# A change to a kernel

A Trainium2 kernel in raw Bass. Each change is traced through the code before it is run; then its result is given, and at the end why.

## The kernel

This version passes the check below. Parts that the changes do not touch are left out, as marked.

~~~python
import concourse.bass as bass
from concourse import mybir
from contextlib import ExitStack
F32 = mybir.dt.float32
BF16 = mybir.dt.bfloat16
I32 = mybir.dt.int32
U32 = mybir.dt.uint32
ALU = mybir.AluOpType
ACT = mybir.ActivationFunctionType
X = mybir.AxisListType.X
P = 128
LN_EPS = 1e-5
BANK = 512
class Count:
    def __init__(self, sem):
        self.sem, self.base, self.n, self.per, self.rounds, self.it = sem, 0, 0, 0, 0, None
# ... lines 17 to 20 left out
        self.base, self.n, self.it, self.per, self.rounds = self.base + self.n, 0, it, per, rounds
    def leave(self):
        assert self.n == self.per, (self.sem, self.n, self.per)
        self.base, self.n, self.it = self.base + self.per * self.rounds, 0, None
# ... lines 25 to 27 left out
def build(nc, h, w_lr_t, att, wf_t, ln_gamma, ln_beta, w_gate_up, w_down, w_qkv_t, qk_bias, v_bias,
          w_out_t, out_bias, distance_decay, wg_t, bg, w_gate_t, w_up_t, w_down_t, out, stage=99, dbg=None):
    TOK, D = h.shape
    NT = TOK // P
    NB = NT // 2
    S = 2 * P
    H0, HD0 = 8, 16
    H1, HD1 = 16, 8
    FI = w_down.shape[1]
    BLK = 16
    NE = wg_t.shape[1]
    HID = w_gate_t.shape[2]
    HC = HID // P
    ctx = ExitStack()
    with ctx:
        def sb(name, shape, dt=F32):
            return ctx.enter_context(nc.sbuf_tensor(name, shape, dt))
        def sem(name):
            return ctx.enter_context(nc.semaphore(name))
        bank = [ctx.enter_context(nc.psum_tensor(f"bank{i}", [P, BANK], F32)) for i in range(8)]
        x = sb("x", [P, NT * D])
        y = sb("y", [P, (NT + 4) * D])
        ident = sb("ident", [P, P])
# ... lines 51 to 58 stand in the diff
        wdm = sb("wdm", [P, NE * HID])
        wqkv = sb("wqkv", [P, 3 * D])
# ... lines 61 to 63 left out
        ob = sb("ob", [P, D])
        wgt = sb("wgt", [P, NE])
        bgb = sb("bgb", [P, NE])
        dd = sb("dd", [P, 1])
        decay = sb("decay", [P, 2 * S])
# ... lines 69 to 74 stand in the diff
        def sbp(name, shape, dt=F32):
            return until_l1.enter_context(nc.sbuf_tensor(name, shape, dt))
        ones = sbp("ones", [P, P])
        stats = sbp("stats", [P, NT * 6])
        mean = sbp("mean", [P, NT])
# ... lines 80 to 87 stand in the diff
            done.mark(dve.tensor_tensor(ln_a[:, :], st6[:, :, 1], st6[:, :, 4], ALU.add))
            done.mark(dve.tensor_tensor(ln_b[:, :], st6[:, :, 1], st6[:, :, 4], ALU.subtract))
# ... lines 90 to 94 left out
            dve.scalar_tensor_tensor(ln_a[:, :], rstd[:, :], 1.0 / D, ln_b[:, :], ALU.mult,
                                     ALU.add).then_inc(var_ready, 1)
# ... lines 97 to 115 left out
        DC = -(-FI // P)
        DR = FI - (DC - 1) * P
# ... lines 118 to 141 left out
        def fp4_steps(dve, done, src, amax, scale, inv, t1, t2, dst, nblk, last=None):
# ... lines 143 to 306 left out
        CH = min(P, NB * H0)
# ... lines 308 to 520 left out
        with nc.Block() as block:
            @block.vector
            def _(dve):
# ... lines 524 to 543 left out
                def stage_b(r):
                    for j in range(FU):
                        dve.wait_ge(silu_ready, r * FU + j + 1)
                        for k in range(2):
                            ins = dve.tensor_tensor(hq[j][:, k * FI:(k + 1) * FI], sg[j][:, k * FI:(k + 1) * FI],
# ... lines 549 to 554 left out
                def stage_c(r):
                    for j in range(FU):
# ... lines 557 to 559 left out
                        for k in range(2):
                            ins = dve.tensor_tensor(v[:, k, :], v[:, k, :], bank[4 * j + 2 * k][:, DC * P:DC * P + D], ALU.add)
# ... lines 562 to 564 left out
                    for j in range(FU):
                        n = r * FU + j
                        for k in range(2):
                            ins = dve.bn_stats(stats[:, bass.ds((n * 2 + k) * 6, 6)], x[:, bass.ds((n * 2 + k) * D, D)])
# ... lines 569 to 588 left out
            def _(pool):
# ... lines 590 to 599 left out
                def hidden(r):
                    for j in range(FU):
                        fp4_finish(pool, r * FU + j, hq[j][:, :], HB, q1[j], q2[j], qs[j], fh_added, fh_sub, fh_quant)
# ... lines 603 to 608 left out
            def _(act):
                def tokens(r, first=False):
                    if not first:
                        act.wait_ge(ly_added, r * FU)
                    for j in range(FU):
                        for k in range(2):
                            t = (r * FU + j) * 2 + k
                            ins = act.activation(ly[j][:, k * D:(k + 1) * D], y[:, bass.ds(t * D, D)], ACT.Identity,
                                                 bias=mr2[:, bass.ds(t, 1)], scale=rstd2[:, bass.ds(t, 1)])
                        ins.then_inc(ly_ready, 1)
                    for j in range(FU):
                        act.wait_ge(xqT_ready, r * FU + j + 1)
                        for k in range(2):
                            ins = act.activation(xqT[j][:, k * P:(k + 1) * P], bank[4 * j + 2 * k][:, 0:P], ACT.Copy)
                        ins.then_inc(xqT_copied, 1)
                    for j in range(FU):
                        act.wait_ge(gu_ready, r * FU + j + 1)
                        for k in range(2):
                            ins = act.activation(sg[j][:, k * FI:(k + 1) * FI], bank[4 * j + 2 * k][:, 0:FI], ACT.Silu)
                        ins.then_inc(silu_ready, 1)
                def hidden(r):
                    for j in range(FU):
                        act.wait_ge(hqT_ready, r * FU + j + 1)
                        for k in range(2):
                            b = bank[4 * j + 2 * k]
                            o = k * DC * P
                            act.activation(hqT[j][:, o:o + (DC - 1) * P], b[:, 0:(DC - 1) * P], ACT.Copy)
                            ins = act.activation(hqT[j][0:DR, o + (DC - 1) * P:o + DC * P], b[0:DR, (DC - 1) * P:DC * P], ACT.Copy)
                        ins.then_inc(hqT_copied, 1)
# ... lines 638 to 645 left out
            def _(pe):
# ... lines 647 to 665 left out
                def hidden(r, last=False):
                    if not last:
                        pe.wait_ge(silu_ready, (r + 2) * FU)
                    for j in range(FU):
                        pe.wait_ge(fh_quant, r * FU + j + 1)
                        for k in range(2):
                            for c in range(DC):
                                m = P if c < DC - 1 else DR
                                mm = pe.transpose(bank[4 * j + 2 * k][0:m, c * P:(c + 1) * P],
                                                  hq[j][:, k * FI + c * P:k * FI + c * P + m], ident[:, :])
                        mm.then_inc(hqT_ready, 1)
                    for j in range(FU):
                        pe.wait_ge(hqT_copied, r * FU + j + 1)
                        for k in range(2):
                            for c in range(DC):
                                m = P if c < DC - 1 else DR
                                o = (k * DC + c) * P
                                mm = pe.matmul(bank[4 * j + 2 * k][:, DC * P:DC * P + D], hqT[j][0:m, o:o + P],
                                               wdn[0:m, c * D:(c + 1) * D], start=(c == 0), stop=(c == DC - 1))
                        mm.then_inc(ffn_ready, 1)
# ... lines 686 to 692 left out
        if stage == 2:
# ... lines 694 to 699 left out
            l0.close()
# ... lines 701 to 707 stand in the diff
        def sbr(name, shape, dt=F32):
            return rt.enter_context(nc.sbuf_tensor(name, shape, dt))
# ... lines 710 to 716 stand in the diff
        rev = sbr("rev", [P, NE])
        ebase_i = sbr("ebase_i", [P, NE], I32)
# ... lines 719 to 724 left out
        cnt = sbr("cnt", [P, NE])
        cnt_i = sbr("cnt_i", [P, NE], I32)
# ... lines 727 to 733 stand in the diff
        slotf = sbr("slotf", [P, NT])
        dist_i = sbr("dist_i", [P, 2 * S], I32)
        dist = sbr("dist", [P, 2 * S])
# ... lines 737 to 743 stand in the diff
            @block.sync
            def _(sp):
                for dst, src in ((wqkv[:, :], w_qkv_t), (wo[:, :], w_out_t), (qkb[:, :], qk_bias),
# ... lines 747 to 749 left out
                    sp.dma_start(dst, src).then_inc(w1_loaded[0], 16)
                for dst, src in ((wgm, w_gate_t), (wum, w_up_t), (wdm, w_down_t)):
# ... lines 752 to 758 stand in the diff
            def _(pool):
                pool.iota(revi[:, :], [[-1, NE]], base=NE, channel_multiplier=0).then_inc(iotas, 1)
                pool.iota(part_i[:, :], [[0, 1]], base=0, channel_multiplier=1).then_inc(iotas, 1)
# ... lines 762 to 783 stand in the diff
                    for j in range(RU):
# ... lines 785 to 787 left out
                act.activation(decay[:, :], dist[:, :], ACT.Exp, scale=-1.0).then_inc(dec_exp, 1)
# ... lines 789 to 791 left out
            def _(pe):
                pe.wait_ge(w1_loaded[0], 128)
# ... lines 794 to 813 left out
            def _(dve):
# ... lines 815 to 820 left out
                dve.sem_inc(lg_done, 1)
                with dve.Fori(0, RDS) as it:
                    for j in range(RU):
                        n = it * RU + j
                        norm_tiles(dve, n * 2, xnR_in[j])
                        norm_tiles(dve, n * 2, y[:, bass.ds(n * S, S)]).then_inc(rx_ready, 1)
                    for j in range(RU):
                        n = it * RU + j
                        dve.wait_ge(lg_ready, n + 1)
                        dve.tensor_tensor(by_e(lg[:, bass.ds(n * 2 * NE, 2 * NE)]), by_e(bank[4 + j][:, 0:2 * NE]),
                                          over_t(bgb[:, :], 2), ALU.add).then_inc(lg_done, 1)
                c = rt_c
                def then(*ins):
# ... lines 834 to 840 stand in the diff
                dve.wait_ge(w1_loaded[0], 128)
# ... lines 842 to 846 left out
                dve.wait_ge(lg_done, NB + 1)
# ... lines 848 to 885 left out
                then(dve.tensor_tensor(padrow[:, :], cnt[:, :], ebase[:, :], ALU.add),
                     dve.tensor_scalar(tl[:, :], cnt[:, :], float(P - 1), None, ALU.add))
                then(dve.tensor_scalar(padrow[:, :], padrow[:, :], part[:, 0:1], None, ALU.add),
# ... lines 889 to 895 stand in the diff
                    then(dve.tensor_copy(dst[:, 0:s], src[:, 0:s]),
                         dve.tensor_tensor(dst[:, s:NE], src[:, s:NE], src[:, 0:NE - s], ALU.add))
# ... lines 898 to 919 left out
        if stage == 25:
            dsem = sem("dsem")
            dbg2 = sb("dbg2", [P, D])
            with nc.Block() as block:
                @block.vector
                def _(dve):
                    dve.memset(dbg2[:, :], 0.0).then_inc(dsem, 1)
                    dve.wait_ge(dsem, 1)
                    dve.tensor_copy(dbg2[:, 0:min(D, 2 * TT)], table[:, 0:min(D, 2 * TT)]).then_inc(dsem, 1)
# ... lines 929 to 933 left out
            return
# ... lines 935 to 945 stand in the diff
                return n * NM + BEFORE.index(op)
            return MISC_OPS.index(op) + (3 if isinstance(n, int) and n == 0 and op in MISC_OPS[:3] else n * NM)
# ... lines 948 to 951 left out
        ma = ExitStack()
# ... lines 953 to 958 stand in the diff
        qst = [sbm(f"qst{j}", [KZ, H1 * S], BF16) for j in range(2)]
        kst = [sbm(f"kst{j}", [KZ, H1 * S], BF16) for j in range(2)]
        va = [sbm(f"va{j}", [P, 2 * H1 * VW]) for j in range(2)]
        sc = [sbm(f"sc{j}", [P, BANK]) for j in range(4)]
        pt = [sbm(f"pt{j}", [P, BANK]) for j in range(2 * HG)]
        rmx = sbm("rmx", [P, 4 * QT])
# ... lines 965 to 975 stand in the diff
        misc_full, misc_free = sem("m_misc_full"), sem("m_misc_free")
        gu_full, tanh_done, h_done = sem("m_gu"), sem("m_tanh"), sem("m_h")
        hT_full, hT_copied, yx_full, yx_copied = sem("m_hT"), sem("m_hT_copied"), sem("m_yx"), sem("m_yx_copied")
        dve_passed, pool_passed, sp_passed = sem("m_dve_passed"), sem("m_pool_passed"), sem("m_sp_passed")
        h_half, qk_ready = sem("m_h_half"), sem("m_qk_ready")
# ... lines 981 to 1002 stand in the diff
                def load_rows(i, t):
                    row = sp.value_load(table[0:1, bass.ds(t, 1)], min_val=0, max_val=DUMMY)
                    sp.dma_start(xr[i][:, :], x_rows[bass.ds(row, P), :]).then_inc(x_in[i], 16)
                def store_rows(i, t):
                    sp.dma_start(y_rows[bass.ds(t * P, P), :], yx[i][:, 0:D]).then_inc(y_out[i], 16)
                def stack(k, j):
                    sp.wait_ge(parts_done, k + 1)
                    sp.sem_inc(sp_passed, 1)
                    sp.dma_start(parts_dram[j].rearrange("p a s n -> p (a s n)"), qkp[:, :]).then_inc(parts_out, 16)
                    sp.wait_ge(parts_out, (k + 1) * 16)
                    sp.sem_inc(sp_passed, 1)
                    for r, (a, b) in enumerate(PAIRS):
                        for s, dst, part in ((0, qst[j], a), (1, kst[j], b)):
# ... lines 1016 to 1046 stand in the diff
                def op_prepare(op, j):
                    if op == "nT":
# ... lines 1049 to 1054 left out
                    else:
                        for k in range(2):
# ... lines 1057 to 1067 stand in the diff
                        for c in range(HC):
                            mm = pe.transpose(G_BANK[:, c * P:(c + 1) * P], hh[:, c * P:(c + 1) * P], ident[:, :])
                        mm.then_inc(hT_full, 1)
                    else:
                        pe.wait_ge(hT_copied, t + 1)
# ... lines 1073 to 1082 stand in the diff
                    pe.wait_ge(subbed, n * UNITS + s - LAG + 1 + EARLY)
                    pe.wait_ge(exped, n * UNITS + s - LAG - 1 + EARLY)
# ... lines 1085 to 1089 left out
                def values(m, g, j):
                    pe.wait_ge(exped, m * UNITS + (g + 1) * HG + EARLY)
# ... lines 1092 to 1099 left out
                def out_op(n, op):
                    pe.wait_ge(misc_free, use(n, op))
                    if op[:2] == "oT":
                        i = int(op[2:])
                        pe.wait_ge(ot_done, (n - (op in BEFORE)) * NHG + i + 2)
                    for k in range(QT):
                        if op[:2] == "oT":
                            mm = pe.transpose(misc[:, k * P:(k + 1) * P], ot[i % 2][:, k * P:(k + 1) * P], ident[:, :])
                        elif op == "aT":
                            mm = pe.transpose(misc[:, k * P:(k + 1) * P], at[:, k * D:(k + 1) * D], ident[:, :])
                        else:
# ... lines 1111 to 1117 stand in the diff
                    for s in range(UNITS):
                        pe.wait_ge(scored_max, n * UNITS + s - 1 + EARLY)
                        for i in range(QT):
                            mm = pe.matmul(S_BANK[s % 2][:, i * S:(i + 1) * S], qst[j][:, s * S + i * P:s * S + (i + 1) * P],
                                           kst[j][:, s * S:(s + 1) * S], start=True, stop=True)
# ... lines 1123 to 1128 stand in the diff
                        for op in SLOT_OPS.get(s, []):
                            if op in ("nT", "qk", "v"):
                                pe.wait_ge(misc_free, use(n, op))
# ... lines 1132 to 1145 stand in the diff
                for m, op in enumerate(("nT", "qk", "v")):
                    if m:
                        pe.wait_ge(misc_free, m)
# ... lines 1149 to 1157 stand in the diff
                    g = groups(NB, s, PV)
                    if g and s < PV:
                        values(g[0], g[1], (NB - 1) % 2)
# ... lines 1161 to 1170 stand in the diff
                    dst = {"nT": nT, "aT": atT}[op]
                    act.wait_ge(misc_full, m + 1)
                    act.activation(dst[:, :], misc[:, 0:S], ACT.Copy).then_inc(misc_free, 1)
                def split_a(k):
# ... lines 1175 to 1177 left out
                    act.activation(qkp[:, 0:2 * S], qk[:, :], ACT.Copy).then_inc(part1, 1)
                def split_b(k):
                    act.wait_ge(rest1, k + 1)
                    act.activation(qkp[:, 2 * S:4 * S], qk[:, :], ACT.Copy).then_inc(part2, 1)
                def tanh(t):
                    act.wait_ge(gu_full, t + 1)
                    act.activation(hh[:, :], G_BANK[:, :], ACT.Tanh, scale=0.5).then_inc(tanh_done, 1)
                def hidden_T(t):
                    act.wait_ge(hT_full, t + 1)
                    act.activation(hT[:, :], G_BANK[:, :], ACT.Copy).then_inc(hT_copied, 1)
                def exp(n, s):
                    u = (s - LAG) % UNITS
# ... lines 1190 to 1195 stand in the diff
                        if not (isinstance(m, int) and m == 0):
                            act.wait_ge(misc_full, use(m, "oT3") + 1 if g else m * NM)
# ... lines 1198 to 1231 stand in the diff
                    g = groups(NB, s, PV + 1)
                    if g and s < PV + 1:
# ... lines 1234 to 1242 stand in the diff
                    dve.wait_ge(misc_full, m + 1)
                    if not (isinstance(k, int) and k == 0):
                        dve.wait_ge(parts_done, k)
                    dve.tensor_tensor(qk[:, :].rearrange("p (s n) -> p s n", s=2), misc[:, :].rearrange("p (s n) -> p s n", s=2),
                                      qkb[:, :].unsqueeze(2).broadcast_to((P, 2, S)), ALU.add).then_inc(misc_free, 1)
                    dve.wait_ge(misc_free, m + 1)
                    dve.sem_inc(qk_ready, 1)
                def v_out(j, m):
                    dve.wait_ge(misc_full, m + 1)
                    for c in range(2):
                        ins = dve.tensor_tensor(va3(j)[:, c, :, 0:HD1], misc[:, c * D:(c + 1) * D].rearrange("p (h w) -> p h w", w=HD1),
                                                vb[:, :].rearrange("p (h w) -> p h w", w=HD1), ALU.add)
                    ins.then_inc(misc_free, 1)
                def norm_next(n):
                    dve.tensor_copy(nin[:, :], y[:, bass.ds(n * S, S)]).then_inc(n_copied, 1)
                def hidden(t):
                    dve.wait_ge(tanh_done, t + 1)
# ... lines 1260 to 1269 stand in the diff
                    dve.wait_ge(misc_full, u + 1)
                    dve.reciprocal(z, o[:, :, :, HD1]).then_inc(rz_done, 1)
# ... lines 1272 to 1275 left out
                def add_attention(m, u):
                    dve.wait_ge(misc_full, u + 1)
                    dve.wait_ge(ob_added, m + 1)
                    dve.tensor_tensor(x[:, bass.ds(m * S, S)], x[:, bass.ds(m * S, S)], misc[:, 0:S],
                                      ALU.add).then_inc(misc_free, 1)
                def out_op(n, op):
                    if op[:2] == "oT":
# ... lines 1283 to 1289 stand in the diff
                            m = n if s else n - 1
                            if first and (s == 0 or op in BEFORE):
                                continue
                            if op == "qk":
# ... lines 1294 to 1302 stand in the diff
                        dve.sem_inc(dve_passed, 1)
                        for i in range(QT):
                            q = (s % 4) * QT + i
                            ins = dve.tensor_tensor_reduce(sc[s % 4][:, i * S:(i + 1) * S], S_BANK[s % 2][:, i * S:(i + 1) * S],
# ... lines 1307 to 1317 stand in the diff
                dve.wait_ge(va_ones, 2)
                for j in range(2):
                    dve.memset(va3(j)[:, :, :, HD1:HD1 + 1], 1.0).then_inc(va_ones, 1)
                norm_next(0)
# ... lines 1322 to 1370 stand in the diff
        g1 = [fin.enter_context(nc.sbuf_tensor(f"g1_{i}", [P, D], F32)) for i in range(GB)]
# ... lines 1372 to 1374 left out
        with nc.Block() as block:
            @block.gpsimd
            def _(pool):
                for t in range(NT):
                    if t >= GB:
                        pool.wait_ge(added2, t - GB + 1)
                    for g, s in ((g1, back1), (g2, back2)):
                        pool.indirect_dma_start(g[t % GB][:, :], None, y_rows[:, :],
                                                bass.IndirectOffsetOnAxis(ap=s[:, t:t + 1], axis=0)).then_inc(gathered[t % GB], 16)
# ... lines 1384 to 1430 left out
def kernel(**inputs):
# ... lines 1432 to 1438 left out
    for name in _INS:
        a = _np.ascontiguousarray(laid[name])
        arrays[f"in_{name}_dram"] = a
        args.append(nc.dram_tensor(f"in_{name}_dram", a.shape, _mybir.dt.from_np(a.dtype), kind="ExternalInput").ap())
# ... lines 1443 to 1447 left out
~~~

## The check

Each version is built for the chip and then run in the instruction-level simulator with its race detector on. The run must end, and the outputs must be finite and agree with the reference within bounds. A version can fail by a data race, a semaphore race, a deadlock, NaN or inf, wrong values, a read of memory that it has not written, or a refusal by the build. The simulator fills memory that was never written with NaN and refuses most reads of bytes that still belong to an earlier tile.

## Change 1, to the kernel above

~~~diff
--- before.py
+++ after.py
@@ -51,8 +51,12 @@
         eps = sb("eps", [P, 1])
         RG = TOK + P
         TILES = (2 * TOK + NE * (P - 1)) // P
-        TAIL = -(-(TILES - 4 * NB) // 4)
-        TT = 4 * (NB + TAIL)
+        TPB = 5
+        MB = -(-TILES // TPB)
+        MB += 1 - MB % 2
+        FREE = NB - MB
+        assert FREE > 0 and FREE % 2 == 1
+        TT = TPB * (MB + 1)
         DUMMY = NE * RG
         wgm = sb("wgm", [P, NE * HID])
         wum = sb("wum", [P, NE * HID])
@@ -69,6 +73,9 @@
         w1 = sb("w1", [P, NT])
         w2 = sb("w2", [P, NT])
         table = sb("table", [P, 2 * TT], I32)
+        slot1 = sb("slot1", [P, NT], U32)
+        slot2 = sb("slot2", [P, NT], U32)
+        padrow_i = sb("padrow_i", [P, NE], U32)
         back1 = sb("back1", [P, NT], U32)
         back2 = sb("back2", [P, NT], U32)
         until_l1 = ExitStack()
@@ -80,8 +87,6 @@
         rstd = sbp("rstd", [P, NT])
         ln_a = sbp("ln_a", [P, NT])
         ln_b = sbp("ln_b", [P, NT])
-        slot1 = sbp("slot1", [P, NT], U32)
-        slot2 = sbp("slot2", [P, NT], U32)
         st6 = stats[:, :].rearrange("p (t s) -> p t s", s=6)
         def ln_finish(dve, done, var_ready, std_ready, n, mean=mean, rstd=rstd):
             dve.wait_ge(done.sem, done.value())
@@ -701,7 +706,7 @@
             return
         l0.close()
         x_rows = nc.dram_tensor("moe_x_rows", [DUMMY + P, D], F32).ap()
-        y_rows = nc.dram_tensor("moe_y_rows", [TT * P, D], F32).ap()
+        y_rows = nc.dram_tensor("moe_y_rows", [TPB * MB * P, D], F32).ap()
         parts_dram = nc.dram_tensor("qk_parts", [2, D, 3, 2, S], BF16).ap()
         w1_loaded = [sem(f"l1_loaded{i}") for i in range(2)]
         rt = ExitStack()
@@ -710,7 +715,7 @@
         xnR = [sbr(f"xnR{j}", [P, S]) for j in range(RU)]
         xnR_in = [sbr(f"xnR_in{j}", [P, S]) for j in range(RU)]
         tri = sbr("tri", [P, P])
-        zero_tile = sbr("zero_tile", [P, D])
+        zero_tile = y[:, NT * D:(NT + 1) * D]
         NL = NT * NE
         lg, lg2, oh1, oh2, u_, pre, cumA, cumB = (sbr(f"rt{i}", [P, NL]) for i in range(8))
         revi = sbr("revi", [P, NE], I32)
@@ -727,7 +732,6 @@
         tl = sbr("tl", [P, NE])
         ctA, ctB = sbr("ctA", [P, NE]), sbr("ctB", [P, NE])
         padrow = sbr("padrow", [P, NE])
-        padrow_i = sbr("padrow_i", [P, NE], U32)
         past = sbr("past", [P, TT * NE])
         past2 = sbr("past2", [P, TT * NE])
         et, first, trow, tcol = (sbr(f"tt{i}", [P, TT]) for i in range(4))
@@ -737,7 +741,7 @@
         iotas, tri_ready, zeroed = sem("iotas"), sem("tri_ready"), sem("zeroed")
         rx_ready, rxT_ready, rxT_copied, lg_ready = sem("r_x_ready"), sem("r_xT_ready"), sem("r_xT_copied"), sem("r_lg_ready")
         lg_done, dec_exp, gate_exp = sem("r_lg_done"), sem("dec_exp"), sem("gate_exp")
-        ranks_ready, route_done, scattered, pads_done = sem("ranks_ready"), sem("route_done"), sem("scattered"), sem("pads_done")
+        ranks_ready = sem("ranks_ready")
         rt_c = Count(sem("route_dve"))
         DIST_AT, MASK_AT, GAP_AT = 9, 21, 22
         with nc.Block() as block:
@@ -752,7 +756,7 @@
                     flat = src.rearrange("p e n -> p (e n)") if len(src.shape) == 3 else src.rearrange("p e c n -> p (e c n)")
                     sp.dma_start(dst[:, :], flat).then_inc(w1_loaded[1], 16)
                 sp.wait_ge(zeroed, 1)
-                sp.dma_start(x_rows[DUMMY:DUMMY + P, :], zero_tile[:, :]).then_inc(w1_loaded[1], 16)
+                sp.dma_start(x_rows[DUMMY:DUMMY + P, :], zero_tile).then_inc(w1_loaded[1], 16)
                 sp.wait_ge(w1_loaded[0], 128)
                 sp.wait_ge(w1_loaded[1], 64)
             @block.gpsimd
@@ -762,22 +766,11 @@
                 pool.iota(tno_i[:, :], [[1, TT]], base=0, channel_multiplier=0).then_inc(iotas, 1)
                 pool.iota(ebase_i[:, :], [[1, NE]], base=0, channel_multiplier=0).then_inc(iotas, 1)
                 pool.iota(dist_i[:, :], [[P, 2], [-1, S]], base=0, channel_multiplier=1).then_inc(iotas, 1)
-                pool.memset(zero_tile[:, :], 0.0).then_inc(zeroed, 1)
-                pool.memset(y[:, NT * D:(NT + 4) * D], 0.0).then_inc(iotas, 1)
+                pool.memset(y[:, NT * D:(NT + 4) * D], 0.0).then_inc(zeroed, 1)
                 pool.memset(tri[:, :], 1.0).then_inc(iotas, 1)
-                pool.wait_ge(iotas, 7)
+                pool.wait_ge(iotas, 6)
                 pool.affine_select(out=tri[:, :], in_=tri[:, :], compare_op=ALU.is_gt, fill=0.0, base=0,
                                    pattern=[[1, P]], channel_multiplier=-1).then_inc(tri_ready, 1)
-                pool.wait_ge(route_done, 1)
-                for t in range(NT):
-                    for s in (slot1, slot2):
-                        pool.indirect_dma_start(x_rows[:, :], bass.IndirectOffsetOnAxis(ap=s[:, t:t + 1], axis=0),
-                                                y[:, t * D:(t + 1) * D], None).then_inc(scattered, 16)
-                for e in range(NE):
-                    pool.indirect_dma_start(x_rows[:, :], bass.IndirectOffsetOnAxis(ap=padrow_i[:, e:e + 1], axis=0),
-                                            zero_tile[:, :], None).then_inc(pads_done, 16)
-                pool.wait_ge(scattered, 32 * NT)
-                pool.wait_ge(pads_done, 16 * NE)
             @block.scalar
             def _(act):
                 with act.Fori(0, RDS) as it:
@@ -834,7 +827,7 @@
                     for i in ins:
                         c.mark(i)
                     dve.wait_ge(c.sem, c.value())
-                dve.wait_ge(iotas, 7)
+                dve.wait_ge(iotas, 6)
                 then(dve.tensor_copy(rev[:, :], revi[:, :]), dve.tensor_copy(part[:, :], part_i[:, :]),
                      dve.tensor_copy(tno[:, :], tno_i[:, :]), dve.tensor_copy(ebase[:, :], ebase_i[:, :]),
                      dve.tensor_copy(dist[:, :], dist_i[:, :]))
@@ -889,7 +882,6 @@
                      dve.tensor_copy(cnt_i[:, :], tl[:, :]))
                 then(dve.tensor_copy(padrow_i[:, :], padrow[:, :]),
                      dve.tensor_scalar(cnt_i[:, :], cnt_i[:, :], P.bit_length() - 1, None, ALU.logical_shift_right))
-                dve.sem_inc(route_done, 1)
                 then(dve.tensor_copy(tl[:, :], cnt_i[:, :]))
                 src, dst, s = tl, ctA, 1
                 while s < NE:
@@ -935,11 +927,13 @@
         UNITS, QT, HG = H1, 2, 4
         NHG = H1 // HG
         LAG, PV = 2, 6
-        SLOT_OPS = {0: ["nT", "gu0"], 1: ["qk"], 2: ["hT0", "v"], 3: ["yx0", "oT3"], 4: ["aT", "gu1"], 5: ["pr"],
-                    6: ["hT1"], 7: ["yx1", "oT0"], 8: ["gu2"], 10: ["hT2"], 11: ["yx2", "oT1"], 12: ["gu3"],
-                    14: ["hT3"], 15: ["yx3", "oT2"]}
+        SLOT_OPS = {0: ["nT"], 1: ["qk"], 2: ["v"], 3: ["oT3"], 4: ["aT"], 5: ["pr"], 7: ["oT0"], 11: ["oT1"], 15: ["oT2"]}
+        TILE_OPS = {}
+        for i in range(TPB):
+            for op, s in (("yx", 3 * i + 3), ("hT", 3 * i + 2), ("gu", 3 * i)):
+                TILE_OPS.setdefault(s, []).append((op, i))
         BEFORE = ("oT3", "aT", "pr")
-        MISC_OPS = [op for s in range(UNITS) for op in SLOT_OPS.get(s, []) if op[:2] not in ("gu", "hT", "yx")]
+        MISC_OPS = [op for s in range(UNITS) for op in SLOT_OPS.get(s, [])]
         NM = len(MISC_OPS)
         def use(n, op):
             if isinstance(n, int) and n == NB:
@@ -953,6 +947,7 @@
         def sbm(name, shape, dt=F32):
             return ma.enter_context(nc.sbuf_tensor(name, shape, dt))
         nT = sbm("nT", [P, S])
+        atT = nT
         nin = sbm("nin", [P, S])
         qk = sbm("qk", [P, 2 * S])
         qkp = sbm("qkp", [P, 3 * 2 * S], BF16)
@@ -965,11 +960,10 @@
         ot = [sbm(f"ot{j}", [P, S]) for j in range(2)]
         rz = sbm("rz", [P, QT * HG])
         at = sbm("at", [P, QT * D])
-        atT = sbm("atT", [P, QT * D])
-        xr = [sbm(f"xr{i}", [P, D]) for i in range(4)]
+        xr = [sbm(f"xr{i}", [P, D]) for i in range(TPB)]
         hh = sbm("hh", [P, HID])
         hT = sbm("hT", [P, HID])
-        yx = [sbm(f"yx{i}", [P, 2 * D]) for i in range(4)]
+        yx = [sbm(f"yx{i}", [P, 2 * D]) for i in range(TPB)]
         S_BANK, T_BANK, G_BANK, U_BANK, misc, O_BANK = bank[0:2], bank[2:4], bank[4], bank[5], bank[6], bank[7]
         scores, scored_max, subbed = sem("m_scores"), sem("m_scored_max"), sem("m_subtracted")
         turned, exped, pv = sem("m_turned"), sem("m_exp"), sem("m_pv")
@@ -981,22 +975,29 @@
         rz_done, ob_added = sem("m_rz"), sem("m_ob_added")
         part1, rest1, part2, parts_done = sem("m_part1"), sem("m_rest1"), sem("m_part2"), sem("m_parts")
         parts_out, stacked, n_copied = sem("m_parts_out"), sem("m_stacked"), sem("m_n_copied")
-        x_in, y_out = [sem(f"m_x_in{i}") for i in range(4)], [sem(f"m_y_out{i}") for i in range(4)]
+        x_in, y_out = [sem(f"m_x_in{i}") for i in range(TPB)], [sem(f"m_y_out{i}") for i in range(TPB)]
+        scattered = sem("m_scattered")
         va_ones, ot_done, stack_zeroed = sem("m_va_ones"), sem("m_ot"), sem("m_stack_zeroed")
         EARLY = 4
-        NITM = NB // 2 - 1
         AFTER = PV - 1 + 2
         def va3(j):
             return va[j][:, :].rearrange("p (c h w) -> p c h w", c=2, w=VW)
         def groups(n, s, at_slot):
             k = s - at_slot + (UNITS if s < at_slot else 0)
             return ((n if s >= at_slot else n - 1), k // HG) if k % HG == 0 else None
-        def batches(eng, body):
-            for j in range(2):
-                body(j, j)
-            with eng.Fori(0, NITM) as it:
+        def batches(eng, body, between):
+            body(0, 0, False)
+            if FREE > 1:
+                with eng.Fori(0, (FREE - 1) // 2) as it:
+                    for j in range(2):
+                        body(it * 2 + 1 + j, 1 - j, False)
+            between()
+            body(FREE, FREE % 2, True)
+            with eng.Fori(0, (MB - 1) // 2) as it:
                 for j in range(2):
-                    body(it * 2 + 2 + j, j)
+                    body(it * 2 + FREE + 1 + j, (FREE + 1 + j) % 2, True)
+        def tile(n, i):
+            return (n - FREE) * TPB + i
         with nc.Block() as block:
             @block.sync
             def _(sp):
@@ -1016,31 +1017,31 @@
                             sp.dma_start(dst[r * HD1:(r + 1) * HD1, :].rearrange("d (h n) -> d h n", n=S),
                                          parts_dram[j].rearrange("(h d) a s n -> a s d h n", d=HD1)[part, s])\
                               .then_inc(stacked, 16)
-                def body(n, j):
+                def body(n, j, tiles):
                     sp.wait_ge(scores, n * UNITS + 1)
                     sp.sem_inc(sp_passed, 1)
                     stack(n + 1, 1 - j)
-                    for i in range(4):
-                        sp.wait_ge(yx_full, n * 4 + i + 1)
-                        sp.sem_inc(sp_passed, 1)
-                        load_rows(i, n * 4 + 4 + i)
-                        sp.wait_ge(yx_copied, n * 4 + i + 2)
-                        sp.sem_inc(sp_passed, 1)
-                        store_rows(i, n * 4 + i)
-                for i in range(4):
+                    if tiles:
+                        for i in range(TPB):
+                            t = tile(n, i)
+                            sp.wait_ge(yx_full, t + 1)
+                            sp.sem_inc(sp_passed, 1)
+                            load_rows(i, t + TPB)
+                            sp.wait_ge(yx_copied, t + 2)
+                            sp.sem_inc(sp_passed, 1)
+                            store_rows(i, t)
+                def first_tiles():
+                    sp.wait_ge(scattered, (2 * NT + NE) * 16)
+                    for i in range(TPB):
+                        load_rows(i, i)
+                for i in range(TPB):
                     sp.sem_inc(y_out[i], 16)
-                    load_rows(i, i)
                 sp.wait_ge(stack_zeroed, 4)
                 stack(0, 0)
-                batches(sp, body)
-                for t in range(4 * NB, TT):
-                    if t + 4 < TT:
-                        sp.wait_ge(yx_full, t + 1)
-                        load_rows(t % 4, t + 4)
-                    sp.wait_ge(yx_copied, t + 2)
-                    store_rows(t % 4, t)
-                for i in range(4):
-                    sp.wait_ge(y_out[i], TT // 4 * 16 + 16)
+                batches(sp, body, first_tiles)
+                for i in range(TPB):
+                    sp.wait_ge(y_out[i], MB * 16 + 16)
+                    sp.wait_ge(x_in[i], (MB + 1) * 16)
                 sp.wait_ge(stacked, (NB + 1) * 16 * 2 * len(PAIRS))
             @block.tensor
             def _(pe):
@@ -1057,11 +1058,12 @@
                             mm = pe.matmul(misc[:, k * D:(k + 1) * D], nT[:, k * P:(k + 1) * P], wqkv[:, 2 * D:3 * D],
                                            start=True, stop=True)
                     mm.then_inc(misc_full, 1)
-                def op_expert(op, i, t, col, more=True):
+                def op_expert(op, i, n, col):
+                    t = tile(n, i)
                     if op == "gu":
                         pe.wait_ge(yx_copied, t + 1)
                         for b, w in ((G_BANK, wgm), (U_BANK, wum)):
-                            mm = pe.matmul(b[:, :], yx[(i - 1) % 4][:, D:2 * D], w[:, bass.ds(col, HID)], start=True, stop=True)
+                            mm = pe.matmul(b[:, :], yx[(i - 1) % TPB][:, D:2 * D], w[:, bass.ds(col, HID)], start=True, stop=True)
                         mm.then_inc(gu_full, 1)
                     elif op == "hT":
                         pe.wait_ge(h_done, t + 1)
@@ -1073,10 +1075,8 @@
                         for c in range(HC):
                             mm = pe.matmul(U_BANK[:, 0:D], hT[:, c * P:(c + 1) * P], wdm[:, bass.ds(col + c * D, D)],
                                            start=(c == 0), stop=(c == HC - 1))
-                        if more:
-                            pe.wait_ge(x_in[(i + 1) % 4], (t + 1) // 4 * 16 + 16 if isinstance(t, int) else
-                                       (t - i) * 4 + (16 if i < 3 else 32))
-                            mm = pe.transpose(U_BANK[:, D:2 * D], xr[(i + 1) % 4][:, :], ident[:, :])
+                        pe.wait_ge(x_in[(i + 1) % TPB], (n - FREE) * 16 + (16 if i < TPB - 1 else 32))
+                        mm = pe.transpose(U_BANK[:, D:2 * D], xr[(i + 1) % TPB][:, :], ident[:, :])
                         mm.then_inc(yx_full, 1)
                 def turn(n, s):
                     u = (s - LAG) % UNITS
@@ -1111,7 +1111,7 @@
                             mm = pe.matmul(misc[:, k * D:(k + 1) * D], atT[:, k * P:(k + 1) * P], wo[:, :],
                                            start=True, stop=True)
                     mm.then_inc(misc_full, 1)
-                def body(n, j):
+                def body(n, j, tiles):
                     first = isinstance(n, int) and n == 0
                     col = {}
                     pe.wait_ge(stacked, (n + 1) * 16 * 2 * len(PAIRS))
@@ -1123,6 +1123,10 @@
                         mm.then_inc(scores, 1)
                         if s >= LAG or not first:
                             turn(n, s)
+                        steps = TILE_OPS.get(s, []) if tiles else []
+                        for op, i in steps:
+                            if op == "yx":
+                                op_expert(op, i, n, col[i])
                         g = groups(n, s, PV)
                         if g and not (first and s < PV):
                             values(g[0], g[1], j if s >= PV else 1 - j)
@@ -1132,14 +1136,17 @@
                                 if op == "nT":
                                     pe.wait_ge(n_copied, n + 2)
                                 op_prepare(op, 1 - j)
-                            elif op[:2] in ("gu", "hT", "yx"):
-                                i = int(op[2:])
-                                if op[:2] == "gu":
-                                    col[i] = pe.value_load(table[0:1, bass.ds(TT + n * 4 + i, 1)], min_val=0,
-                                                           max_val=(NE - 1) * HID)
-                                op_expert(op[:2], i, n * 4 + i, col[i])
                             elif not (first and op in BEFORE):
                                 out_op(n, op)
+                        for op, i in steps:
+                            if op == "gu":
+                                col[i] = pe.value_load(table[0:1, bass.ds(TT + tile(n, i), 1)], min_val=0,
+                                                       max_val=(NE - 1) * HID)
+                            if op != "yx":
+                                op_expert(op, i, n, col[i])
+                def first_tile():
+                    pe.wait_ge(x_in[0], 16)
+                    pe.transpose(U_BANK[:, D:2 * D], xr[0][:, :], ident[:, :]).then_inc(yx_full, 1)
                 pe.sem_inc(scores, 1)
                 pe.sem_inc(turned, EARLY)
                 pe.sem_inc(pv, 2)
@@ -1149,9 +1156,7 @@
                     else:
                         pe.wait_ge(n_copied, 1)
                     op_prepare(op, 0)
-                pe.wait_ge(x_in[0], 16)
-                pe.transpose(U_BANK[:, D:2 * D], xr[0][:, :], ident[:, :]).then_inc(yx_full, 1)
-                batches(pe, body)
+                batches(pe, body, first_tile)
                 for s in range(AFTER):
                     if s < LAG:
                         turn(NB, s)
@@ -1161,10 +1166,6 @@
                     for op in SLOT_OPS.get(s, []):
                         if op in BEFORE:
                             out_op(NB, op)
-                for t in range(4 * NB, TT):
-                    col = pe.value_load(table[0:1, TT + t:TT + t + 1], min_val=0, max_val=(NE - 1) * HID)
-                    for op in ("gu", "hT", "yx"):
-                        op_expert(op, t % 4, t, col, more=t + 1 < TT)
             @block.scalar
             def _(act):
                 def evacuate(op, m):
@@ -1190,6 +1191,13 @@
                     act.wait_ge(turned, n * UNITS + s - LAG + 1 + EARLY)
                     act.wait_ge(pv, n * NHG + (s - LAG) // HG - 1 + 2)
                     act.activation(pt[u % (2 * HG)][:, :], T_BANK[u % 2][:, :], ACT.Exp, scale=-1.0).then_inc(exped, 1)
+                def subtract(n, s):
+                    act.wait_ge(scored_max, n * UNITS + s + 1 + EARLY)
+                    for i in range(QT):
+                        q = (s % 4) * QT + i
+                        ins = act.activation(sc[s % 4][:, i * S:(i + 1) * S], sc[s % 4][:, i * S:(i + 1) * S],
+                                             ACT.Identity, scale=-1.0, bias=rmx[:, q:q + 1])
+                    ins.then_inc(subbed, 1)
                 def outputs(m, g):
                     act.wait_ge(pv, m * NHG + g + 1 + 2)
                     if g < 2:
@@ -1198,34 +1206,36 @@
                     else:
                         act.wait_ge(misc_full, use(m, f"oT{g - 2}") + 1)
                     act.activation(ot[g % 2][:, :], O_BANK[:, (g % 2) * S:(g % 2 + 1) * S], ACT.Copy).then_inc(ot_done, 1)
-                def body(n, j):
+                def body(n, j, tiles):
                     first = isinstance(n, int) and n == 0
                     for s in range(UNITS):
                         for op in SLOT_OPS.get((s - 1) % UNITS, []):
                             m = n if s else n - 1
-                            if first and (s == 0 or op in BEFORE):
-                                continue
-                            if op[:2] == "gu":
-                                tanh(m * 4 + int(op[2:]))
-                            elif op[:2] == "hT":
-                                hidden_T(m * 4 + int(op[2:]))
-                            elif op in ("nT", "aT"):
+                            if op in ("nT", "aT") and not (first and op in BEFORE):
                                 evacuate(op, use(m, op))
+                        for op, i in (TILE_OPS.get(s - 1, []) if tiles else []):
+                            if op == "gu":
+                                tanh(tile(n, i))
+                            elif op == "hT":
+                                hidden_T(tile(n, i))
                         g = groups(n, s, PV + 1)
                         if g and not (first and s < PV + 1):
                             outputs(*g)
                         if s >= LAG or not first:
                             exp(n, s)
+                        if not tiles:
+                            subtract(n, s)
                         if s == 2:
                             split_a(n + 1)
                         if s == 4:
                             split_b(n + 1)
                 act.sem_inc(exped, EARLY)
+                act.sem_inc(subbed, EARLY)
                 act.sem_inc(ot_done, 1)
                 evacuate("nT", 0)
                 split_a(0)
                 split_b(0)
-                batches(act, body)
+                batches(act, body, lambda: None)
                 for s in range(AFTER):
                     if "aT" in SLOT_OPS.get(s - 1, []):
                         evacuate("aT", use(NB, "aT"))
@@ -1234,9 +1244,6 @@
                         outputs(*g)
                     if s < LAG:
                         exp(NB, s)
-                for t in range(4 * NB, TT):
-                    tanh(t)
-                    hidden_T(t)
             @block.vector
             def _(dve):
                 def qk_out(k, m):
@@ -1260,10 +1267,19 @@
                     dve.scalar_tensor_tensor(hh[:, :], hh[:, :], 1.0, G_BANK[:, :], ALU.add, ALU.mult).then_inc(h_half, 1)
                     dve.wait_ge(h_half, t + 1)
                     dve.scalar_tensor_tensor(hh[:, :], hh[:, :], 0.5, U_BANK[:, :], ALU.mult, ALU.mult).then_inc(h_done, 1)
-                def yx_copy(i, t, cols=2 * D):
-                    dve.wait_ge(yx_full, t + 2)
-                    dve.wait_ge(y_out[i], (t - i) * 4 + 16)
-                    dve.tensor_copy(yx[i][:, 0:cols], U_BANK[:, 0:cols]).then_inc(yx_copied, 1)
+                def yx_copy(i, n):
+                    dve.wait_ge(yx_full, tile(n, i) + 2)
+                    dve.wait_ge(y_out[i], (n - FREE) * 16 + 16)
+                    dve.tensor_copy(yx[i][:, :], U_BANK[:, 0:2 * D]).then_inc(yx_copied, 1)
+                def first_tile():
+                    dve.wait_ge(yx_full, 1)
+                    dve.tensor_copy(yx[TPB - 1][:, D:2 * D], U_BANK[:, D:2 * D]).then_inc(yx_copied, 1)
+                def rest_a(k):
+                    dve.wait_ge(part1, k + 1)
+                    dve.tensor_tensor(qk[:, :], qk[:, :], qkp[:, 0:2 * S], ALU.subtract).then_inc(rest1, 1)
+                def rest_b(k):
+                    dve.wait_ge(part2, k + 1)
+                    dve.tensor_tensor(qkp[:, 4 * S:6 * S], qk[:, :], qkp[:, 2 * S:4 * S], ALU.subtract).then_inc(parts_done, 1)
                 def normalise(m, i, u):
                     o = misc[:, 0:QT * P].rearrange("p (k h w) -> p k h w", k=QT, w=VW)
                     z = rz[:, :].rearrange("p (k h) -> p k h", k=QT)
@@ -1283,7 +1299,7 @@
                         normalise(n - (op in BEFORE), int(op[2:]), use(n, op))
                     elif op == "pr":
                         add_attention(n - 1, use(n, op))
-                def body(n, j):
+                def body(n, j, tiles):
                     first = isinstance(n, int) and n == 0
                     for s in range(UNITS):
                         for op in SLOT_OPS.get((s - 1) % UNITS, []):
@@ -1294,9 +1310,7 @@
                                 qk_out(m + 1, use(m, op))
                             elif op == "v":
                                 v_out(1 - j, use(m, op))
-                            elif op[:2] == "yx":
-                                yx_copy(int(op[2:]), m * 4 + int(op[2:]))
-                            elif op not in ("nT", "aT") and op[:2] not in ("gu", "hT"):
+                            else:
                                 out_op(m, op)
                         dve.wait_ge(scores, n * UNITS + s + 2)
                         dve.wait_ge(turned, n * UNITS + s - 3 + EARLY)
@@ -1307,11 +1321,22 @@
                                                            decay[:, i * S:(i + 1) * S], 1.0, -3.0e38,
                                                            ALU.mult, ALU.max, rmx[:, q:q + 1])
                         ins.then_inc(scored_max, 1)
-                        for op in SLOT_OPS.get(s - 1, []):
-                            if op[:2] == "gu":
-                                hidden(n * 4 + int(op[2:]))
+                        if tiles:
+                            for op, i in TILE_OPS.get(s, []):
+                                if op == "yx":
+                                    yx_copy(i, n)
+                            for op, i in TILE_OPS.get(s - 1, []):
+                                if op == "gu":
+                                    hidden(tile(n, i))
+                        if s == 3:
+                            rest_a(n + 1)
+                        if s == 5:
+                            rest_b(n + 1)
                         if s == 8:
                             norm_next(n + 2)
+                        if s == 13:
+                            v = x[:, bass.ds(n * S, S)].rearrange("p (k d) -> p k d", d=D)
+                            dve.tensor_tensor(v, v, ob[:, :].unsqueeze(1).broadcast_to((P, 2, D)), ALU.add).then_inc(ob_added, 1)
                 dve.sem_inc(scored_max, EARLY)
                 for j in range(2):
                     dve.memset(va3(j)[:, :, :, HD1:VW], 0.0).then_inc(va_ones, 1)
@@ -1322,49 +1347,39 @@
                 qk_out(0, 1)
                 norm_next(1)
                 v_out(0, 2)
-                dve.wait_ge(yx_full, 1)
-                dve.tensor_copy(yx[3][:, D:2 * D], U_BANK[:, D:2 * D]).then_inc(yx_copied, 1)
-                batches(dve, body)
+                rest_a(0)
+                rest_b(0)
+                batches(dve, body, first_tile)
                 for op in SLOT_OPS[UNITS - 1]:
-                    if op[:2] == "yx":
-                        yx_copy(int(op[2:]), (NB - 1) * 4 + int(op[2:]))
-                    else:
-                        out_op(NB - 1, op)
+                    out_op(NB - 1, op)
                 for op in BEFORE:
                     out_op(NB, op)
-                for t in range(4 * NB, TT):
-                    hidden(t)
-                    yx_copy(t % 4, t, 2 * D if t + 1 < TT else D)
             @block.gpsimd
             def _(pool):
-                def rest_a(k):
-                    pool.wait_ge(part1, k + 1)
-                    pool.tensor_tensor(qk[:, :], qk[:, :], qkp[:, 0:2 * S], ALU.subtract).then_inc(rest1, 1)
-                def rest_b(k):
-                    pool.wait_ge(part2, k + 1)
-                    pool.tensor_tensor(qkp[:, 4 * S:6 * S], qk[:, :], qkp[:, 2 * S:4 * S], ALU.subtract).then_inc(parts_done, 1)
-                def body(n, j):
-                    for s in range(UNITS):
-                        pool.wait_ge(scored_max, n * UNITS + s + 1 + EARLY)
-                        pool.sem_inc(pool_passed, 1)
-                        for i in range(QT):
-                            q = (s % 4) * QT + i
-                            ins = pool.tensor_scalar(sc[s % 4][:, i * S:(i + 1) * S], sc[s % 4][:, i * S:(i + 1) * S],
-                                                     -1.0, rmx[:, q:q + 1], ALU.mult, ALU.add)
-                        ins.then_inc(subbed, 1)
-                        if s == 2:
-                            rest_a(n + 1)
-                        if s == 4:
-                            rest_b(n + 1)
-                        if s == 8:
-                            v = x[:, bass.ds(n * S, S)].rearrange("p (k d) -> p k d", d=D)
-                            pool.tensor_tensor(v, v, ob[:, :].unsqueeze(1).broadcast_to((P, 2, D)), ALU.add).then_inc(ob_added, 1)
-                pool.sem_inc(subbed, EARLY)
+                def body(n, j, tiles):
+                    if tiles:
+                        for s in range(UNITS):
+                            pool.wait_ge(scored_max, n * UNITS + s + 1 + EARLY)
+                            pool.sem_inc(pool_passed, 1)
+                            for i in range(QT):
+                                q = (s % 4) * QT + i
+                                ins = pool.tensor_scalar(sc[s % 4][:, i * S:(i + 1) * S], sc[s % 4][:, i * S:(i + 1) * S],
+                                                         -1.0, rmx[:, q:q + 1], ALU.mult, ALU.add)
+                            ins.then_inc(subbed, 1)
                 for st in (*qst, *kst):
                     pool.memset(st[:, :].bitcast(U32), 0).then_inc(stack_zeroed, 1)
-                rest_a(0)
-                rest_b(0)
-                batches(pool, body)
+                for t in range(NT):
+                    for s in (slot1, slot2):
+                        pool.indirect_dma_start(x_rows[:, :], bass.IndirectOffsetOnAxis(ap=s[:, t:t + 1], axis=0),
+                                                y[:, t * D:(t + 1) * D], None).then_inc(scattered, 16)
+                for e in range(NE):
+                    pool.indirect_dma_start(x_rows[:, :], bass.IndirectOffsetOnAxis(ap=padrow_i[:, e:e + 1], axis=0),
+                                            zero_tile, None).then_inc(scattered, 16)
+                pool.wait_ge(subbed, FREE * UNITS + EARLY)
+                body(FREE, FREE % 2, True)
+                with pool.Fori(0, (MB - 1) // 2) as it:
+                    for j in range(2):
+                        body(it * 2 + FREE + 1 + j, (FREE + 1 + j) % 2, True)
         ma.close()
         fin = ExitStack()
         GB = 8
~~~

### Trace

1. Hunks in order.
 - Geometry: `TPB`, `MB`, `FREE`; `TT = TPB * (MB + 1)`.
 - `slot1`, `slot2`, `padrow_i` move to the outer context.
 - `y_rows` becomes `TPB*MB*P` rows. `zero_tile` becomes an alias of `y[:, NT*D:(NT+1)*D]`.
 - Semaphores `route_done`, `scattered`, `pads_done` leave; `m_scattered` and one more each of `x_in`, `y_out` arrive.
 - Pool: one memset now feeds `zeroed`, `iotas` target is 6, and the scatters leave the routing block.
 - `SLOT_OPS` keeps only misc ops; `TILE_OPS` holds gu/hT/yx.
 - `atT = nT`; five `xr` and five `yx`.
 - `batches` runs FREE batches without tiles, then MB with tiles.
 - SP, PE, ACT and DVE bodies take `tiles`. ACT gains `subtract`; DVE gains `rest_a`, `rest_b` and the `ob` add. Expert tails are removed.
 - Pool issues the scatters, then subtracts only in tile batches.

2. Do the batch numbers and parities cover 0..NB-1? TOK is not printed. With NT=32, NE=8 as a sample: NB=16, TILES=9208//128=71, MB=15, FREE=1, TT=80. Batches are 0, then `body(1, 1, True)`, then seven trips giving n=2,3,...,15 with parities 0,1. With FREE=5: body 0, two trips giving 1..4 with `1 - j` = 1,0, then 5, then 6 with parity (5+1)%2=0. Both agree with n%2. `MB += 1 - MB % 2` makes MB odd, so (MB-1)//2 is whole. Tiles number TPB*MB, at least TILES.

3. Table reach: the last `load_rows` is t+TPB = 5*MB+4 = TT-1, in bounds. The column half is read up to TT+5*MB-1. The code filling table entries past the real tiles is left out; its arrays are sized by `TT`. Stores reach row 5*MB*P-1, the end of `y_rows`.

4. Are the iota counts right? revi, part_i, tno_i, ebase_i, dist_i and tri give 6, which Pool and DVE both await. The `y` memset feeds `zeroed`, and SP waits it before its DMA. That memset covers columns NT*D to (NT+4)*D; `norm_tiles` writes `y` at n*S, below NT*D, so the two do not overlap. `norm_next(n + 2)` only reads the tail, and its last read is block NB+1, ending at (NT+4)*D.

5. Do the scatters still have their operands? `slot1`, `slot2` and `padrow_i` are in the outer context, so closing the routing stack does not hand their bytes away. DVE writes `padrow_i` inside `then(...)`, which waits, and the block ends afterwards. The count is 2*NT+NE DMAs at 16 each, exactly `(2 * NT + NE) * 16`. SP waits the full sum before the first `load_rows`, and no partial sum is used. The DMA page's warning about shared semaphores does not bite for a full total.

6. Tile schedule by hand. Slots: gu at 0,3,6,9,12; hT at 2,5,8,11,14; yx at 3,6,9,12,15. ACT and the gu half of DVE look at s-1, up to 14, so all are met inside 16 slots. DVE looks at yx in its own slot, including 15. Thus every tile closes in its batch.

7. First tile: PE `first_tile` makes yx_full=1 and DVE makes yx_copied=1, writing `yx[4][:, D:2D]`. gu0 waits yx_copied>=1 and reads `yx[(0-1)%5]`=yx[4]. ACT tanh runs at s=1, DVE hidden at s=1, PE hT at slot 2, ACT hidden_T at s=3, PE yx early in slot 3 (yx_full=2). DVE `yx_copy` waits tile+2=2, making yx_copied=2. gu1 in slot 3 waits t+1=2, and stands after yx in the PE stream. DVE reaches `yx_copy` after incrementing scored_max for s=3, and of the misc ops it needs only v from slot 2 before that. No cycle there. U_BANK is rewritten by gu1 only after the copy, so no bank conflict.

8. x_in: for i<4 the wait is (n-FREE)*16+16, for i=4 it is +32. First trip: 16, and 32 on xr[0]. That second load is issued when yx_full>=1, so it does arrive. Last batch: (MB-1)*16+32=(MB+1)*16, equal to SP's final wait. SP overwrites xr[i] after yx_full>=t+1, the count of the transpose of tile t. y_out is 16 initially, plus 16 per store; `yx_copy` waits (n-FREE)*16+16, and SP ends with MB*16+16. Consistent.

9. Two engines now increment `subbed`. ACT gives EARLY plus 16 per free batch. Pool waits `FREE * UNITS + EARLY`, which is all of ACT's increments, before its own first. PE's waits up to that total can therefore be met only by ACT, and later ones need Pool's ordered additions. At the tail NB*16+4 is available and s=1 asks NB*16+4.

10. Can ACT's subtract deadlock with exp? `exp(n, s)` needs turned for unit s-2. PE turns it in slot s after `subtract(n, s-2)`, which is earlier on ACT. `subtract(n, s)` needs only DVE's scoring, which needs scores of slot s. PE issues those before its turn. DVE's reuse of `sc[s%4]` and its `rmx` columns waits turned for unit s-4, hence after the subtract. The operation is -x + max, with an SBUF [P,1] bias, legal on ScalarE.

11. rest_a/rest_b on DVE: qk_out at s=2, split_a on ACT at s=2, rest_a at the end of s=3, split_b on ACT at s=4, rest_b at s=5. Is there a cycle at s=3? ACT at s=2 needs scored_max of s=2 and turned from slot 2, both earlier. At s=4 ACT first does tanh(1), whose gu1 needs DVE's yx_copy at s=3, placed before rest_a. Fine. Same-engine hazards on `qk`: rest_b waits part2, which follows rest1. The next qk_out waits parts_done. In the prologue, rest_a(0) comes after qk_out(0) and v_out(0), which free misc first. The left-out lines of `split_a` guard `qkp`; the diff does not touch them.

12. The `ob` add at s=13 of n increments ob_added to n+1. `add_attention(n)` comes at s=6 of n+1, waits that value, and so orders DVE after its own write. The last batch has ob_added=NB before the tail.

13. `atT = nT`: nT is read by qk and v in slots 1 and 2. ACT writes the aT copy after misc_full for aT, which PE raises after those matmuls; the TensorE page has matmuls complete in program order. The next nT copy follows the misc_full of a transpose issued after pr. In the tail the same order holds.

14. Misc indices: `MISC_OPS` remains nT,qk,v,oT3,aT,pr,oT0,oT1,oT2, NM=9, so `use` is unchanged. DVE's `else` now sends nT and aT to `out_op`, whose printed branches ignore them. With n a register equal to 1, m=n-1 reaches `use` only for g=3 or oT2, so the integer-zero special cases are not needed.

15. Between phases: PE, DVE and SP wait on each other only for x_in[0] and yx_full=1. `stack(FREE)` was issued in the batch before. Pool's scatters depend on nothing in this block, so SP's wait ends. Semaphore totals are three out, three in. In `ma`, xr and yx add 1536 B and atT gives back 1024 B; the total cannot be formed, and growth is small.

16. No fault found. The riskiest new access is ACT's in-place `subtract` sharing `subbed` with Pool. It is closed by `pool.wait_ge(subbed, FREE * UNITS + EARLY)`, with DVE's `turned` wait guarding reuse. The remaining doubt lies in the unprinted space total and table code. The forecast is a pass.

Verdict before the run: it passes the check (chance of passing: 80 in 100).

### Result

The version passed the check.

## Why change 1 passed

A near version failed with a semaphore race:

~~~text
SemaphoreRace: PE (I-4156) waits for semaphore $173 m_subtracted >= 84, which can be met by Activation (I-6325) (incremented it to 84) and also by Pool (I-8394) (incremented it to 85): on hardware the wait may pass after either.
~~~

From that version to this one:

~~~diff
--- before.py
+++ after.py
@@ -1376,4 +1376,5 @@
                     pool.indirect_dma_start(x_rows[:, :], bass.IndirectOffsetOnAxis(ap=padrow_i[:, e:e + 1], axis=0),
                                             zero_tile, None).then_inc(scattered, 16)
+                pool.wait_ge(subbed, FREE * UNITS + EARLY)
                 body(FREE, FREE % 2, True)
                 with pool.Fori(0, (MB - 1) // 2) as it:
~~~

The riskiest change is that one counter, `subbed`, now has two incrementing engines. ScalarE's `subtract` raises it in batches without tiles, and Pool's body raises it in the others. The message's 84 fits `FREE * UNITS + EARLY` with FREE = 5 and UNITS = 16. PE reaches that wait at n = 5, s = 1, from `pe.wait_ge(subbed, n * UNITS + s - LAG + 1 + EARLY)`, because it needs unit 79 subtracted.

In the near version Pool's first subtract waits only for `scored_max` >= 85. VectorE gives that after it has scored unit 80. Its own `turned` wait of 81 proves units only up to 76 transposed, and the scores of unit 80 stand in the PE stream just after the transpose of unit 77. ScalarE's subtract of unit 79 may then still be pending. An early Pool increment could raise the count to 84 while unit 79 is unfinished. The checker reports this pair: Activation increments to 84 and Pool to 85, and either may meet the wait.

The added `pool.wait_ge(subbed, FREE * UNITS + EARLY)` holds Pool until all 84 increments are in, namely 4 at the start and 80 from ScalarE. Every PE wait up to 84 is then met by ScalarE alone, and every higher value needs Pool, whose increments follow.

The rule comes from the message: a wait must not be one that either of two unordered increments of different engines can meet. The simulator passed this version; a chip was not run.

The trace in hindsight. The forecast was right. Step 9 decided it: it named both incrementing engines, gave Pool's wait the value `FREE * UNITS + EARLY`, and showed that later counts need Pool. The message's 84 agrees with that value for FREE = 5, a case that step 2 tried. Step 3 left open the code that fills the table, and step 11 rested on the left-out guard in `split_a`; step 15 could not form the space total. The pass settles that the build found space and that the simulator met no fault in those unprinted parts for the tested inputs.

To carry over. When a change hands one counting semaphore from one engine to another between phases, check that the second engine's first increment is ordered after the first one's full count, or after every wait that is to be met by the first one's increments alone. Waiting for its input data alone did not order it so here.
